# A change to a kernel

A Trainium2 kernel in raw Bass. Each change is traced through the code before it is run; then its result is given, and at the end why.

## The inputs

From the reference program:

~~~python
kernel_name = 'mk_xattn_ffn_d1_seqx_r2_e051e2'
~~~

The reference program's inputs, by name, type and shape:

~~~text
x: float32 [8, 224, 1024]
ctx_2048: float32 [8, 750, 1024]
itok_BxS_0_1023: int32 [8, 224]
L0_xattn_W_kvc: float32 [1024, 256]
L0_xattn_W_dq: float32 [1024, 384]
L0_xattn_W_uq: float32 [384, 2048]
L0_xattn_W_qr: float32 [384, 1024]
L0_xattn_W_uk: float32 [256, 2048]
L0_xattn_W_kr: float32 [256, 64]
L0_xattn_W_uv: float32 [256, 2048]
L0_xattn_W_o: float32 [2048, 1024]
L0_ffn_weight: float32 [1024, 1024]
L0_ffn_bias: float32 [1024]
~~~

## The kernel

This version passes the check below. Parts that the changes do not touch are left out, as marked.

~~~python
import math
import concourse.bass as bass
from concourse import mybir
from contextlib import ExitStack
B, LQ, D = 8, 224, 1024
LK = 750
H, HD = 16, 128
KVC, QC, R = 256, 384, 64
LOOKBACK = 8
NEG = -1e30
EPS = 1e-5
SCALE = 1.0 / math.sqrt(HD + R)
HALF = R // 2
T = B * LQ
NS = 4
N = T // NS
BPS = B // NS
W = LOOKBACK + 1
QT_ = 14
TK = QT_ * W
NT = N // QT_
TPB = LQ // QT_
PAIRS = H // 2
PQ = PAIRS * QT_
HQ = H * QT_
KD, KC, KV = D // 128, QC // 128, KVC // 128
CK = 125
CPB = LK // CK
NC = BPS * CPB
PREFETCH = 7
ROWS = LK + 2
MEAN_ROW, MASKED_ROW = LK, LK + 1
KVR = KVC + R
TW = R + R + KVC + 1
GW = R + TW
GR = 8
AHEAD = 6
PT_LAG, LAG = 4, 5
UW = 512
WR = 4
U_DQ, U_PAIR, U_WO, U_FF = 0, 8, 40, 88
UNITS = 104
SPLIT_UNITS = U_FF
NORM = [(0, 1), (1, 2), (2, 4), (4, 6), (6, 8)]
NG = len(NORM)
G4 = 4
HALF_M = KD // 2
OUT_UNITS = [("value", n) for n in range(G4)]
# ... lines 49 to 53 left out
C_ID, C_BM = 0, 128
C_QC = C_BM + TK
C_QS = C_QC + LQ
C_KCS = C_QS + LQ
C_ONE = C_KCS + CPB * R
C_W750 = C_ONE + 128
CW = C_W750 + 1
P_PERM, P_E14 = 0, 128
P_J = P_E14 + TK
P_BASE = P_J + 1
PW = P_BASE + NS * NT
# ... lines 65 to 87 left out
def program(nc, x, ctx, seg, kvc, kvct, kr, dq, uq, uk, qr, uv, wo, ff, ffn, bias, cst, pre, out):
    f32, f32r, i32 = mybir.dt.float32, mybir.dt.float32r, mybir.dt.int32
    ALU, ACT, AX = mybir.AluOpType, mybir.ActivationFunctionType, mybir.AxisListType
    ds = bass.ds
    table = nc.dram_tensor("key_table", (BPS * ROWS, TW), f32).ap()
    ctx_ = ExitStack()
    with ctx_:
        def sb(name, shape, dt=f32):
            return ctx_.enter_context(nc.sbuf_tensor(name, shape, dt))
        def sem(name):
            return ctx_.enter_context(nc.semaphore(name))
        with nc.sbuf_tensor("big_split", [128, KV * H * N + PAIRS * N], f32r) as BIG_R:
            pass
        BIG = sb("big", [128, KV * H * N + PAIRS * N])
        SPL = sb("split", [128, 2 * KD * N], f32r)
        X = sb("x_sb", [128, KD, N])
        QCS = sb("qc_split", [128, 2, KC, N], f32r)
        G = sb("gathered", [128, GR, GW])
        KT = sb("keys_t", [128, 2, 4 * TK])
        SOFT = sb("soft", [128, 2 * HQ + 4 * 2 * TK + 2 * HQ])
        WRAW = sb("w_raw", [128, WR, UW])
        WHI = sb("w_high", [128, WR, UW], f32r)
        WLO = sb("w_low", [128, WR, UW], f32r)
        KVW = sb("kv_weights", [128, 2, KD, KVR], f32r)
        C = sb("consts", [128, CW])
        PERM = sb("perm", [128, 128], f32r)
        ROW = sb("row", [128, 2, TW])
        RT = sb("row_rope_tmp", [128, 2, 2, R])
        IDX = sb("idx", [128, NS * NT], i32)
        IDXR = sb("idx_ring", [128, GR], i32)
        BIAS = sb("bias_sb", [128, KD])
        ALPHA, ALPHA2 = sb("alpha", [128, KD]), sb("alpha2", [128, KD])
        eps = sb("eps", [128, 1])
        PS = ctx_.enter_context(nc.psum_tensor("ps", [128, 8, 512], f32))
        QKV = BIG[:, 0:KV * H * N].rearrange("p (d h n) -> p d h n", d=KV, h=H)
        QKV2 = BIG[:, 0:KV * H * N].rearrange("p (e n) -> p e n", n=N)
        QR = BIG[:, KV * H * N:].rearrange("p (a n) -> p a n", a=PAIRS)
        CRAW = BIG[:, 0:4 * KD * CK].rearrange("p (b k n) -> p b (k n)", b=4, k=KD)
        o = 4 * KD * CK
        CEN = BIG[:, o:o + KD * N].rearrange("p (k n) -> p k n", k=KD)
        SQ = BIG[:, o + KD * N:o + 2 * KD * N].rearrange("p (k n) -> p k n", k=KD)
        XN = SQ
        o += 2 * KD * N
        CSPL = BIG_R[:, o:o + 3 * 2 * KD * CK].rearrange("p (b s n) -> p b s n", b=3, s=2)
        FF_ROWS = [X[:, :, :].rearrange("p k n -> p (k n)")[:, D * i:D * (i + 1)] for i in range(3)]
        FF_ROWS += [WRAW[:, 2 * i:2 * i + 2, :].rearrange("p b n -> p (b n)") for i in range(2)]
        Y = SPL[:, :].rearrange("p (s k n) -> p s k n", s=2, k=KD)
        NOPE = SPL[:, 0:4 * N].rearrange("p (b s n) -> p b s n", b=2, s=2)
        RSP = SPL[:, 4 * N:6 * N].rearrange("p (s n) -> p s n", s=2)
        ATT = SPL[:, :].rearrange("p (b s j n) -> p b s j n", b=2, s=2, j=G4)
        CS = BIG_R[:, KV * H * N:].rearrange("p (b s d n) -> p b s d n", b=2, s=2, d=KV)
        o = 4 * KD * CK
        PRE, SEG_I, SEG_F = BIG[:, o:o + PW], BIG[0:QT_, o + 384:o + 512].bitcast(i32), BIG[0:QT_, o + 512:o + 640]
        IDX_TMP = [BIG[0:TK, o + 640 + 128 * i:o + 768 + 128 * i] for i in range(4)]
        o += 1152
        KVC_F, KVC_T = BIG[:, o:o + KD * KVC], BIG[:, o + KD * KVC:o + KD * KVC + KV * D]
        KR_F = BIG[:, o + KD * KVC + KV * D:o + KD * KVC + KV * D + KV * R]
        o += KD * KVC + KV * D + KV * R
        FF_ROWS += [BIG[:, o:o + D], KVC_T[:, 0:D], KVC_T[:, D:2 * D]]
        RSTD, VE = SOFT[:, 0:N], SOFT[:, N:2 * N]
        TMP = SOFT[:, 2 * N:4 * N].rearrange("p (b n) -> p b n", b=2)
        SSB = SOFT[:, 0:2 * HQ].rearrange("p (b n) -> p b n", b=2)
        SM = SOFT[:, 2 * HQ:2 * HQ + 8 * TK].rearrange("p (b e n) -> p b e n", b=4, e=2)
        PT = SOFT[:, 2 * HQ + 8 * TK:].rearrange("p (b n) -> p b n", b=2)
        STAT = sb("stat", [128, 4, 2, 2])
        SMAX, SSUM = STAT[:, :, 0, :], STAT[:, :, 1, :]
        IDENT, BM = C[:, C_ID:C_ID + 128], C[0:PQ, C_BM:C_BM + TK]
        ONES = C[:, C_ONE:C_ONE + 128]
        def psn(bank):
            return PS[:, bank, 0:N]
# ... lines 158 to 162 left out
        g_dma = [sem(f"g_dma{i}") for i in range(GR)]
        row_dma = [sem(f"row_dma{i}") for i in range(2)]
        mean_dma, masked_dma = sem("mean_dma"), sem("masked_dma")
        credit = {}
        def csem(name, slots, owner):
            s_ = sem(name)
            credit[name] = (s_, slots, owner)
            return s_
        names = ("idx_seg idx_mm idx_chain idx_ready fold_mm w0_hi w0_lo perm_ready alpha_abs alpha_ready clear masked_set "
                 "ctx_hi ctx_lo tab_mm mean_ev mean_clear  "
                 "w_hi w_lo "
                 "ln_sum ln_part ln_mean_mm ln_sub ln_sq ln_sqsum ln_var_mm ln_ve ln_std ln_inv ln_n1 ln_n2 y_hi y_lo "
                 "qc_mm qc_f qc_hi qc_lo nope_hi nope_lo abs_mm rp_hi rp_lo swap_mm "
                 "idx_copied kt_mm sm_max sm_exp sm_rec sm_norm "
                 "cs_hi cs_lo att_hi ff_ab").split()
        S = {n_: sem(n_) for n_ in names}
        row_kv, row_rt, row_sum = csem("row_kv", 2, "act"), csem("row_rt", 2, "dve"), csem("row_sum", 2, "pool")
        mean_mm = csem("mean_mm", 1, "pe")
        w_used, w_sgn = csem("w_used", WR, "pe"), csem("w_sgn", WR, "dve")
        ln_rstd = csem("ln_rstd", 1, "dve")
        abs_even, abs_odd = csem("abs_even", 1, "act"), csem("abs_odd", 1, "dve")
        rope_t1, rope_t2, rope_ev = csem("rope_t1", 1, "dve"), csem("rope_t2", 1, "dve"), csem("rope_ev", 1, "pool")
        kt_ev, s_ev, sm_mask = csem("kt_ev", 1, "act"), csem("s_ev", 2, "act"), csem("sm_mask", 2, "dve")
        pt_ev, pv_ev = csem("pt_ev", 1, "act"), csem("pv_ev", 2, "dve")
        s_mm, st_mm, pt_mm, pv_mm = csem("s_mm", 2, "pe"), csem("st_mm", 2, "pe"), csem("pt_mm", 4, "pe"), csem("pv_mm", GR, "pe")
        att_lo, x_add = csem("att_lo", 2, "dve"), csem("x_add", 4, "dve")
        ff_t = csem("ff_t", 5, "dve")
        ff_add = csem("ff_add", 1, "pool")
        credit["out_dma"] = (out_dma, 32, "sp")
        def value_unit(n):
            return U_WO + OUT_UNITS.index(("value", n))
        def used(s, u):
            return s * UNITS + (u + 1 + WR)
        def give_credits(eng, who):
            for s_, slots, owner in credit.values():
                if owner == who:
                    eng.sem_inc(s_, slots)
        block = ctx_.enter_context(nc.Block())
        def steps(eng, step, s, last):
            for i in range(GR):
                step(s, i, i)
            with eng.Fori(1, NT // GR) as k:
                for r in range(GR):
                    step(s, k * GR + r, r)
            for i in range(NT, last):
                step(s, i, i % GR)
        def has(i, lag):
            return not isinstance(i, int) or 0 <= i - lag < NT
        @block.sync
        def _(sp):
# ... lines 213 to 218 left out
            def ctx_load(n, slot):
                sp.dma_start(CRAW[:, slot, :], ctx[ds(n, 1), :, :].rearrange("a p n -> (a p) n")).then_inc(ctx_dma[slot], 16)
            ctx_load(0, 0)
            ctx_load(1, 1)
# ... lines 223 to 228 left out
            sp.dma_start(BIAS[:, :], bias).then_inc(const_dma, 16)
            ctx_load(3, 3)
            def xn_load(n):
                for h in range(2):
                    sp.dma_start(XN[:, HALF_M * h:HALF_M * (h + 1), :].rearrange("p k n -> p (k n)"),
                                 x[ds(n, 1), :, HALF_M * N * h:HALF_M * N * (h + 1)].rearrange("a p n -> (a p) n")).then_inc(xn_dma, 16)
            sp.wait_ge(S["alpha_ready"], 1)
            xn_load(0)
            for c in range(4, PREFETCH):
                sp.wait_ge(S["ctx_lo"], c - 3)
                ctx_load(c, c - 4)
            def unit(s, u, slot, src, width):
                if isinstance(u, int) and u < WR:
                    sp.wait_ge(w_sgn, s * 16 + u + 1)
                elif isinstance(u, int) and u >= U_FF + WR:
                    sp.wait_ge(w_sgn, s * 16 + (u - U_FF) + 1)
                else:
                    sp.wait_ge(S["w_lo"], s * SPLIT_UNITS + u - WR + 1)
                sp.dma_start(WRAW[:, slot, 0:width], src).then_inc(w_dma[slot], 16)
            with sp.Fori(0, NS) as s:
                for c in range(PREFETCH, NC):
                    sp.wait_ge(S["ctx_lo"], s * NC + c - 3)
                    ctx_load(s * NC + c, c % 4)
                    if c == PREFETCH:
                        sp.wait_ge(out_dma, (s + 1) * 32)
                    if c < PREFETCH + 2:
                        part = slice(HALF_M * (c - PREFETCH) * N, HALF_M * (c - PREFETCH + 1) * N)
                        sp.dma_start(X[:, :, :].rearrange("p k n -> p (k n)")[:, part],
                                     x[ds(s, 1), :, part].rearrange("a p n -> (a p) n")).then_inc(x_dma, 16)
                for u in range(U_PAIR):
                    unit(s, u, u % WR, dq[u], 3 * 128)
# ... lines 260 to 265 left out
                for v, (kind, n) in enumerate(OUT_UNITS):
                    unit(s, U_WO + v, v % WR, *((uv[n], 256) if kind == "value" else (wo[n], 512)))
                for v in range(2 * KD):
                    unit(s, U_FF + v, v % WR, ff[v], 512)
                    if v == 3:
                        sp.wait_ge(S["cs_lo"], (s + 1) * (H + 1))
                        for c in range(4):
                            ctx_load(s * NC + (NC + c), c)
                for c in range(4, PREFETCH):
                    sp.wait_ge(S["ctx_lo"], s * NC + (NC + c - 3))
                    ctx_load(s * NC + (NC + c), c - 4)
                sp.wait_ge(S["ln_sqsum"], s * 2 + 2)
                xn_load(s + 1)
                for h in range(2):
                    sp.wait_ge(ff_add, s * KD + (HALF_M * (h + 1) + 1))
                    part = slice(HALF_M * h * N, HALF_M * (h + 1) * N)
                    sp.dma_start(out[ds(s, 1), :, part].rearrange("a p n -> (a p) n"),
                                 X[:, :, :].rearrange("p k n -> p (k n)")[:, part]).then_inc(out_dma, 16)
            sp.wait_ge(out_dma, 32 + 32 * NS)
            sp.wait_ge(xn_dma, 32 * NS + 32)
            for c in range(4):
                sp.wait_ge(ctx_dma[c], 16 * NC // 4 * NS + (32 if c < PREFETCH - 4 else 16))
        @block.gpsimd
        def _(pool):
# ... lines 290 to 298 left out
            def low(s, u, slot, width):
                pool.wait_ge(S["w_hi"], s * SPLIT_UNITS + u + 1)
                pool.tensor_tensor(WLO[:, slot, 0:width], WRAW[:, slot, 0:width], WHI[:, slot, 0:width].bitcast(f32),
                                   ALU.subtract).then_inc(S["w_lo"], 1)
            def gather(r):
                pool.indirect_dma_start(out=G[0:TK, r, R:GW], out_offset=None, in_=table,
                                        in_offset=bass.IndirectOffsetOnAxis(ap=IDXR[0:TK, r:r + 1], axis=0)).then_inc(g_dma[r], 16)
            def normalise(r, e):
                return pool.tensor_tensor(SM[0:PQ, r % 4, e, :], SM[0:PQ, r % 4, e, :],
                                          SSUM[0:PQ, r % 4, e:e + 1].to_broadcast([PQ, TK]), ALU.mult)
            def step(s, k, r):
                tile = s * NT + k * GR + r
                pool.wait_ge(pv_mm, tile + 1)
                pool.wait_ge(S["sm_rec"], tile - AHEAD + 1)
                normalise(r - AHEAD, 0)
                pool.tensor_copy(IDXR[0:TK, r:r + 1], IDX[0:TK, ds(tile, 1)]).then_inc(S["idx_copied"], 1)
                pool.wait_ge(S["idx_copied"], s * (NT - GR + 1) + k * GR + (r - GR + 2))
                normalise(r - AHEAD, 1).then_inc(S["sm_norm"], 1)
                gather(r)
            def finish(s, i):
                pool.wait_ge(S["sm_rec"], s * NT + i + 1)
                normalise(i, 0)
                normalise(i, 1).then_inc(S["sm_norm"], 1)
# ... lines 322 to 324 left out
            with pool.Fori(0, NS) as s:
                for c in range(NC):
# ... lines 327 to 338 left out
                    if t == 0:
                        pool.tensor_tensor(acc, kv, ROW[0:CK, e, R:R + 1].to_broadcast([CK, KVC]), ALU.add).then_inc(row_sum, 1)
                    else:
                        pool.wait_ge(row_sum, n + 2)
                        pool.tensor_tensor(acc, acc, kv, ALU.add).then_inc(row_sum, 1)
                    if c >= NC - 4:
                        low(s, c - (NC - 4), c - (NC - 4), 384)
                pool.memset(G[0:1, 2:4, R:3 * R], 0.0).then_inc(S["mean_clear"], 1)
                pool.memset(G[0:1, 2:4, GW - 1:GW], 0.0).then_inc(S["mean_clear"], 1)
                for u in range(4, 8):
                    low(s, u, u % WR, 384)
                pool.wait_ge(S["mean_clear"], s * 2 + 2)
                pool.wait_ge(S["mean_ev"], s + 1)
                low(s, 8, 0, 384)
                mean_rows = table.rearrange("(b r) w -> r b w", r=ROWS)[MEAN_ROW:MEAN_ROW + 1, :, :]
# ... lines 354 to 357 left out
                for p in range(PAIRS):
# ... lines 359 to 369 left out
                    pool.wait_ge(rope_t2, s * PAIRS + p + 2)
                    pool.tensor_tensor(QR[:, p, :], TMP[:, 0, :], TMP[:, 1, :], ALU.add).then_inc(rope_ev, 1)
                low(s, U_WO + 3, 3, 256)
                for i in range(GR - AHEAD):
                    finish(s, i)
                with pool.Fori(1, NT // GR) as k:
                    for r in range(GR):
                        step(s, k, r)
                for i in range(NT - AHEAD, NT):
                    finish(s, i)
                for v, (kind, n) in enumerate(OUT_UNITS):
                    if v >= WR:
                        low(s, U_WO + v, v % WR, 256 if kind == "value" else 512)
                for m in range(KD):
                    pool.wait_ge(S["ff_ab"], s * KD + m + 1)
                    pool.tensor_tensor(X[:, m, :], X[:, m, :], CEN[:, m, :], ALU.add).then_inc(ff_add, 1)
        @block.scalar
        def _(act):
            give_credits(act, "act")
            def high(s, u, slot, width):
                act.wait_ge(w_dma[slot], s * (UNITS // WR * 16) + (u // WR + 1) * 16)
                act.wait_ge(w_used, s * UNITS + u + 1)
                act.activation(WHI[:, slot, 0:width], WRAW[:, slot, 0:width], ACT.Copy).then_inc(S["w_hi"], 1)
            def high_in_pair(s, p, v, width):
                act.wait_ge(w_dma[v % WR], s * (UNITS // WR * 16) + p * 16 + (U_PAIR // WR + v // WR + 1) * 16)
                act.wait_ge(w_used, s * UNITS + p * 4 + (U_PAIR + v + 1))
                act.activation(WHI[:, v % WR, 0:width], WRAW[:, v % WR, 0:width], ACT.Copy).then_inc(S["w_hi"], 1)
            def norm_high(s, l, i):
                a, b = NORM[i]
                act.wait_ge(S["ln_sub"], s * (2 * NG) + NG * l + i + 1)
                act.activation(Y[:, 0, a:b, :], CEN[:, a:b, :], ACT.Copy).then_inc(S["y_hi"], 1)
            def norm_square(s, l):
                act.wait_ge(S["ln_sub"], s * (2 * NG) + NG * l + NG)
                act.activation(SQ[:, :, :], CEN[:, :, :], ACT.Square).then_inc(S["ln_sq"], 1)
            def norm_std(s, l):
                act.wait_ge(S["ln_var_mm"], s * 2 + l + 1)
                act.activation(TMP[:, 0, :], psn(3), ACT.Sqrt, bias=eps[:, :]).then_inc(S["ln_std"], 1)
                act.activation(VE, psn(3), ACT.Identity, bias=eps[:, :]).then_inc(S["ln_ve"], 1)
            def ctx_high(s, c):
                act.wait_ge(ctx_dma[c % 4], s * (16 * NC // 4) + (c // 4 + 1) * 16)
                if 3 <= c < NC:
                    act.wait_ge(S["tab_mm"], s * NC + c - 2)
                act.activation(CSPL[:, c % 3, 0, :], CRAW[:, c % 4, :], ACT.Copy).then_inc(S["ctx_hi"], 1)
            def store_rows(s, c):
                b, t = c // CPB, c % CPB
                act.wait_ge(row_sum, s * NC + c + 3)
                act.dma_start(table[b * ROWS + t * CK:b * ROWS + (t + 1) * CK, :], ROW[0:CK, c % 2, :]).then_inc(row_dma[c % 2], 16)
# ... lines 417 to 434 left out
            with act.Fori(0, NS) as s:
                for c in range(NC):
                    n, e = s * NC + c, c % 2
                    if c:
                        store_rows(s, c - 1)
                    act.wait_ge(S["tab_mm"], n + 1)
                    if c >= 2:
                        act.wait_ge(row_dma[e], s * (16 * NC // 2) + (c // 2) * 16)
                    act.wait_ge(row_sum, n + 1)
                    act.activation(ROW[0:CK, e, 2 * R:2 * R + KVC], PS[0:CK, 6 + e, 0:KVC], ACT.Copy).then_inc(row_kv, 1)
                    if c + 3 < NC:
                        ctx_high(s, c + 3)
                    if c == 4:
                        act.wait_ge(w_used, used(s, -1))
                        for i in range(3):
                            norm_high(s, 0, i)
                    if c == 5:
                        for i in range(3, NG):
                            norm_high(s, 0, i)
                    if c == 6:
                        norm_square(s, 0)
                    if c == 10:
                        norm_std(s, 0)
                    if c >= NC - 4:
                        high(s, c - (NC - 4), c - (NC - 4), 384)
                store_rows(s, NC - 1)
                high(s, 4, 0, 384)
                high(s, 5, 1, 384)
                high(s, 6, 2, 384)
                high(s, 7, 3, 384)
                act.wait_ge(mean_mm, s + 2)
                act.activation(G[0:1, 2:4, 3 * R:3 * R + KVC], PS[0:1, 7, :].rearrange("p (b n) -> p b n", b=BPS),
                               ACT.Copy).then_inc(S["mean_ev"], 1)
                for m in range(KC):
                    act.wait_ge(S["qc_f"], s * KC + m + 1)
                    act.activation(QCS[:, 0, m, :], TMP[:, m % 2, :], ACT.Copy).then_inc(S["qc_hi"], 1)
                    high(s, 8 + m, m % WR, 384)
                def pair(p, next_width):
                    high_in_pair(s, p, 3, 512)
                    for h in range(2):
                        act.wait_ge(w_used, s * UNITS + p * 4 + (U_PAIR + h + 1 + WR))
                        act.activation(NOPE[:, h, 0, :], psn(h), ACT.Copy).then_inc(S["nope_hi"], 1)
                        high_in_pair(s, p, 4 + h, next_width)
                    act.wait_ge(w_used, s * UNITS + p * 4 + (U_PAIR + 2 + 1 + WR))
                    act.activation(RSP[:, 0, :], psn(4), ACT.Copy).then_inc(S["rp_hi"], 1)
                    high_in_pair(s, p, 6, next_width)
                    act.wait_ge(S["abs_mm"], s * H + p * 2 + 1)
                    act.activation(QKV[:, :, ds(p, 1), :].rearrange("p d a n -> p d (a n)"), PS[:, 2:4, 0:N], ACT.Copy).then_inc(abs_even, 1)
# ... lines 483 to 512 left out
                def sum_high(n):
                    if n >= 2:
                        act.wait_ge(w_used, used(s, value_unit(n - 2)))
                    for part in ((0, 1), (1, 2)) if n == 0 else ((0, 2),):
                        d = slice(*part)
                        act.activation(CS[:, n % 2, 0, d, :], QKV[:, d, n, :], ACT.Copy).then_inc(S["cs_hi"], 1)
                sum_high(0)
                sum_high(1)
                for v, (kind, n) in enumerate(OUT_UNITS):
                    if kind == "value":
# ... lines 523 to 525 left out
                        act.wait_ge(w_used, used(s, U_WO + v))
                        act.activation(ATT[:, g % 2, 0, j, :], psn(n % 2), ACT.Copy).then_inc(S["att_hi"], 1)
                        if n + 2 < H:
                            sum_high(n + 2)
# ... lines 530 to 536 left out
                for c in range(3):
                    act.wait_ge(ctx_dma[c], s * (16 * NC // 4) + (16 * NC // 4 + 16))
                    act.activation(CSPL[:, c, 0, :], CRAW[:, c, :], ACT.Copy).then_inc(S["ctx_hi"], 1)
                norm_std(s, 1)
                for m in range(KD):
                    act.wait_ge(ff_t, s * KD + m + 6)
                    act.activation(CEN[:, m, :], CEN[:, m, :], ACT.Identity, bias=BIAS[:, m:m + 1],
                                   scale=ALPHA2[:, m:m + 1]).then_inc(S["ff_ab"], 1)
        @block.vector
        def _(dve):
# ... lines 547 to 552 left out
            def chain(ins):
                link[0] += 1
                ins.then_inc(S["idx_chain"], 1)
                dve.wait_ge(S["idx_chain"], link[0])
            chain(dve.tensor_copy(segf, segi))
            dve.tensor_scalar(segf, segf, -1.0, float(LK + LOOKBACK), ALU.max, ALU.min).then_inc(S["idx_seg"], 1)
            dve.wait_ge(S["w0_hi"], 1)
            chain(dve.tensor_tensor(KVW[:, 1, :, 0:KVC], KVC_F.rearrange("p (k n) -> p k n", k=KD),
                                    KVW[:, 0, :, 0:KVC].bitcast(f32), ALU.subtract))
            dve.wait_ge(S["w0_hi"], 2)
            dve.tensor_tensor(KVW[:, 1, :, KVC:KVR], PS[:, 0, :].rearrange("p (k n) -> p k n", k=KD),
                              KVW[:, 0, :, KVC:KVR].bitcast(f32), ALU.subtract).then_inc(S["w0_lo"], 1)
            def ctx_low(n, c):
                dve.wait_ge(S["ctx_hi"], n + 1)
                dve.tensor_tensor(CSPL[:, c % 3, 1, :], CRAW[:, c % 4, :], CSPL[:, c % 3, 0, :].bitcast(f32),
                                  ALU.subtract).then_inc(S["ctx_lo"], 1)
            for c in range(3):
                ctx_low(c, c)
            dve.wait_ge(S["idx_mm"], 1)
            chain(dve.tensor_scalar(a_, PS[0:TK, 1, 0:128], 0.0, None, ALU.is_ge))
            chain(dve.tensor_scalar(b_, PS[0:TK, 1, 0:128], float(LK - 1 + LOOKBACK), None, ALU.is_le))
            chain(dve.tensor_tensor(a_, a_, b_, ALU.mult))
            chain(dve.tensor_scalar(k_, PS[0:TK, 1, 0:128], PRE[0:TK, P_J:P_J + 1], None, ALU.subtract))
            chain(dve.tensor_scalar(b_, k_, 0.0, None, ALU.is_ge))
            chain(dve.tensor_scalar(m_, k_, float(LK - 1), None, ALU.is_le))
            chain(dve.tensor_tensor(b_, b_, m_, ALU.mult))
            chain(dve.scalar_tensor_tensor(out=b_, in0=k_, scalar=float(MASKED_ROW), in1=b_, op0=ALU.subtract, op1=ALU.mult))
            chain(dve.scalar_tensor_tensor(out=b_, in0=b_, scalar=float(MASKED_ROW - MEAN_ROW), in1=a_, op0=ALU.add, op1=ALU.mult))
            chain(dve.scalar_tensor_tensor(out=b_, in0=b_, scalar=float(MEAN_ROW), in1=PRE[0:TK, P_BASE:P_BASE + 128],
                                           op0=ALU.add, op1=ALU.add))
            dve.tensor_copy(IDX[0:TK, :], b_).then_inc(S["idx_ready"], 1)
            dve.wait_ge(const_dma, 16 * 2)
            dve.wait_ge(S["alpha_abs"], KD)
            dve.tensor_scalar(ALPHA2[:, :], ALPHA[:, :], 2.0 / D, None, ALU.mult).then_inc(S["alpha_ready"], 1)
            def norm_sum(s):
                dve.tensor_reduce(TMP[:, 0, :], XN.rearrange("p k n -> p n k"), AX.X, ALU.add).then_inc(S["ln_sum"], 1)
            def norm_center(s, l, i):
                a, b = NORM[i]
                if i == 0:
                    dve.wait_ge(S["ln_mean_mm"], s * 2 + l + 1)
                dve.tensor_tensor(CEN[:, a:b, :], (X if l else XN)[:, a:b, :], psn(2)[:, None, :].to_broadcast([128, b - a, N]),
                                  ALU.subtract).then_inc(S["ln_sub"], 1)
            def norm_low(s, l, i):
                a, b = NORM[i]
                dve.wait_ge(S["y_hi"], s * (2 * NG) + NG * l + i + 1)
                dve.tensor_tensor(Y[:, 1, a:b, :], CEN[:, a:b, :], Y[:, 0, a:b, :].bitcast(f32),
                                  ALU.subtract).then_inc(S["y_lo"], 1)
            def norm_sqsum(s, l):
                dve.wait_ge(S["ln_sq"], s * 2 + l + 1)
                dve.tensor_reduce(TMP[:, 1, :], SQ[:, :, :].rearrange("p k n -> p n k"), AX.X, ALU.add).then_inc(S["ln_sqsum"], 1)
            def norm_rstd(s, l, between=None):
                n = s * 2 + l
                dve.wait_ge(S["ln_std"], n + 1)
                dve.reciprocal(RSTD, TMP[:, 0, :]).then_inc(S["ln_inv"], 1)
                if between:
                    between(0)
                dve.wait_ge(S["ln_inv"], n + 1)
                dve.tensor_tensor(TMP[:, 1, :], RSTD, RSTD, ALU.mult).then_inc(S["ln_n1"], 1)
                if between:
                    between(1)
                dve.wait_ge(S["ln_n1"], n + 1)
                dve.wait_ge(S["ln_ve"], n + 1)
                dve.scalar_tensor_tensor(out=TMP[:, 1, :], in0=TMP[:, 1, :], scalar=-0.5, in1=VE, op0=ALU.mult,
                                         op1=ALU.mult).then_inc(S["ln_n2"], 1)
                dve.wait_ge(S["ln_n2"], n + 1)
                dve.scalar_tensor_tensor(out=RSTD, in0=TMP[:, 1, :], scalar=1.5, in1=RSTD, op0=ALU.add,
                                         op1=ALU.mult).then_inc(ln_rstd, 1)
            with dve.Fori(0, NS) as s:
                for c in range(NC):
# ... lines 622 to 627 left out
                                                PS[0:CK, 6 + e, KVC:KVR].rearrange("p (a n) -> p a n", a=2),
                                                cs[:, None, :].to_broadcast([CK, 2, HALF]), ALU.mult)
                    ins.then_inc(row_rt, 1)
                    if c + 3 < NC:
                        ctx_low(n + 3, c + 3)
                    if c == 1:
                        dve.wait_ge(xn_dma, s * 32 + 32)
                        norm_sum(s)
                    if c == 3:
                        dve.wait_ge(ff_add, s * KD + 1)
                    for i in {3: (0, 1, 2), 4: (3, 4)}.get(c, ()):
                        norm_center(s, 0, i)
                    for i in {5: (0, 1, 2), 6: (3, 4)}.get(c, ()):
                        norm_low(s, 0, i)
                    if c == 8:
                        norm_sqsum(s, 0)
                    if c == 11:
                        norm_rstd(s, 0)
                dve.wait_ge(ln_rstd, s * 2 + 2)
                for m in range(KC):
                    n = s * KC + m
                    if m < KC - 1:
                        dve.wait_ge(S["qc_mm"], s * (KC - 1) + m + 1)
                    else:
                        dve.wait_ge(w_used, used(s, U_PAIR - 1))
                    dve.tensor_tensor(TMP[:, m % 2, :], psn(4 + m), RSTD, ALU.mult).then_inc(S["qc_f"], 1)
                    dve.wait_ge(S["qc_hi"], n + 1)
                    dve.tensor_tensor(QCS[:, 1, m, :], TMP[:, m % 2, :], QCS[:, 0, m, :].bitcast(f32),
                                      ALU.subtract).then_inc(S["qc_lo"], 1)
                with dve.Fori(0, PAIRS) as p:
                    for h in range(2):
                        n = s * H + p * 2 + h
                        dve.wait_ge(S["nope_hi"], n + 1)
                        dve.tensor_tensor(NOPE[:, h, 1, :], psn(h), NOPE[:, h, 0, :].bitcast(f32),
                                          ALU.subtract).then_inc(S["nope_lo"], 1)
                    n = s * PAIRS + p
                    dve.wait_ge(S["rp_hi"], n + 1)
                    dve.tensor_tensor(RSP[:, 1, :], psn(4), RSP[:, 0, :].bitcast(f32), ALU.subtract).then_inc(S["rp_lo"], 1)
                    dve.wait_ge(rope_ev, n + 1)
                    rep = [128, BPS, LQ]
# ... lines 668 to 674 left out
                def step(s, i, r):
                    n, q = s * NT + i, r
                    if has(i, 0):
# ... lines 678 to 680 left out
                        dve.tensor_tensor(sm, PS[0:PQ, 3 + q % 2, 0:2 * TK].rearrange("p (e n) -> p e n", e=2),
                                          BM[:, None, :].to_broadcast([PQ, 2, TK]), ALU.add).then_inc(sm_mask, 1)
                        dve.wait_ge(sm_mask, n + 3)
                        dve.tensor_reduce(SMAX[0:PQ, q % 4, :], sm, AX.X, ALU.min).then_inc(S["sm_max"], 1)
# ... lines 685 to 694 left out
                def sum_low(n):
                    for part in ((0, 1), (1, 2)) if n == 0 else ((0, 2),):
                        d = slice(*part)
                        dve.wait_ge(S["cs_hi"], s * (H + 1) + n + part[1])
                        dve.tensor_tensor(CS[:, n % 2, 1, d, :], QKV[:, d, n, :], CS[:, n % 2, 0, d, :].bitcast(f32),
                                          ALU.subtract).then_inc(S["cs_lo"], 1)
                dve.wait_ge(pv_ev, s * NT + NT + 2)
                sum_low(0)
                sum_low(1)
                for v, (kind, i) in enumerate(OUT_UNITS):
                    if kind == "value":
                        g, j = i // G4, i % G4
                        dve.wait_ge(S["att_hi"], s * H + i + 1)
                        dve.tensor_tensor(ATT[:, g % 2, 1, j, :], psn(i % 2), ATT[:, g % 2, 0, j, :].bitcast(f32),
                                          ALU.subtract).then_inc(att_lo, 1)
                        if i + 2 < H:
                            sum_low(i + 2)
                    else:
# ... lines 713 to 715 left out
                        if last_group and m == KD - 1:
                            dve.wait_ge(S["ln_part"], s * (KD - 1) + KD - 2)
                            dve.tensor_tensor(TMP[:, 0, :], TMP[:, 0, :], X[:, m, :], ALU.add).then_inc(S["ln_part"], 1)
                        if i == 0:
                            dve.wait_ge(x_dma, s * 32 + 32)
# ... lines 721 to 723 left out
                        if last_group and m == KD - 1:
                            dve.wait_ge(S["ln_part"], s * (KD - 1) + KD - 1)
                            dve.tensor_tensor(TMP[:, 0, :], TMP[:, 0, :], psn(4 + m % 4), ALU.add).then_inc(S["ln_sum"], 1)
                        dve.tensor_tensor(X[:, m, :], X[:, m, :], psn(4 + m % 4), ALU.add).then_inc(x_add, 1)
                        if last_group and 0 < m < KD - 1:
                            dve.wait_ge(x_add, n + 5)
                            if m > 1:
                                dve.wait_ge(S["ln_part"], s * (KD - 1) + m - 1)
                            dve.tensor_tensor(TMP[:, 0, :], X[:, 0, :] if m == 1 else TMP[:, 0, :], X[:, m, :],
                                              ALU.add).then_inc(S["ln_part"], 1)
                dve.wait_ge(x_add, (s + 1) * (KD * H // G4) + 4)
                def signs(v):
                    dve.wait_ge(w_dma[v % WR], s * (UNITS // WR * 16) + ((U_FF + v) // WR + 1) * 16)
                    dve.wait_ge(w_used, s * UNITS + U_FF + v + 1)
                    dve.tensor_scalar(WHI[:, v % WR, :], WRAW[:, v % WR, :], 0.0, 0.5, ALU.is_ge, ALU.subtract).then_inc(w_sgn, 1)
                signs(0)
                norm_center(s, 1, 0)
                norm_center(s, 1, 1)
                norm_low(s, 1, 0)
                signs(1)
                norm_center(s, 1, 2)
                norm_low(s, 1, 1)
                norm_center(s, 1, 3)
                norm_low(s, 1, 2)
                signs(2)
                signs(3)
                norm_center(s, 1, 4)
                norm_low(s, 1, 3)
                signs(4)
                norm_low(s, 1, 4)
                signs(5)
                signs(6)
                signs(7)
                signs(8)
                norm_sqsum(s, 1)
                for v in range(9, 12):
                    signs(v)
                ctx_low(s * NC + NC, 0)
                signs(12)
                ctx_low(s * NC + NC + 1, 1)
                signs(13)
                ctx_low(s * NC + NC + 2, 2)
                norm_rstd(s, 1, lambda i: signs(14 + i))
                dve.wait_ge(ln_rstd, s * 2 + 3)
                for m in range(KD):
                    n = s * KD + m
                    h = m // HALF_M
                    dve.wait_ge(w_used, used(s, U_FF + KD * (h + 1) - 1))
                    dve.tensor_tensor(CEN[:, m, :], psn(4 * (1 - h) + m % 4), RSTD, ALU.mult).then_inc(ff_t, 1)
        @block.tensor
        def _(pe):
            give_credits(pe, "pe")
            pe.wait_ge(fold_dma, 16 * 2)
            for m in range(KD):
                for k in range(KV):
                    last = pe.matmul(PS[:, 0, R * m:R * (m + 1)], KVC_T[:, D * k + 128 * m:D * k + 128 * (m + 1)],
                                     KR_F[:, R * k:R * (k + 1)], start=(k == 0), stop=(k == KV - 1))
            last.then_inc(S["fold_mm"], 1)
            pe.wait_ge(S["idx_seg"], 1)
# ... lines 783 to 785 left out
            def three(out_, whi, wlo, xhi, xlo, first, final):
                pe.matmul(out_, whi, xhi, start=first, stop=False)
                pe.matmul(out_, whi, xlo, start=False, stop=False)
                return pe.matmul(out_, wlo, xhi, start=False, stop=final)
            def w_tile(slot, t):
                return WHI[:, slot, 128 * t:128 * (t + 1)], WLO[:, slot, 128 * t:128 * (t + 1)]
            with pe.Fori(0, NS) as s:
                pe.wait_ge(ff_t, s * KD + 1)
                for c in range(NC):
                    n, e = s * NC + c, c % 2
                    pe.wait_ge(S["ctx_lo"], n + 1)
                    pe.wait_ge(row_rt, n + 1)
                    pe.wait_ge(row_kv, n + 1)
                    for k in range(KD):
                        hi, lo = (CSPL[:, c % 3, z, CK * k:CK * (k + 1)] for z in range(2))
                        last = three(PS[0:CK, 6 + e, 0:KVR], hi, lo, KVW[:, 0, k, :], KVW[:, 1, k, :], k == 0, k == KD - 1)
                    last.then_inc(S["tab_mm"], 1)
                    if c == 9:
                        pe.wait_ge(S["ln_sqsum"], s * 2 + 1)
                        pe.matmul(psn(3), ONES, TMP[:, 1, :], start=True, stop=True).then_inc(S["ln_var_mm"], 1)
                    if c == 3:
                        pe.wait_ge(S["ln_sum"], s * 2 + 1)
                        pe.matmul(psn(2), ONES, TMP[:, 0, :], start=True, stop=True).then_inc(S["ln_mean_mm"], 1)
                    if c == 1:
                        pe.wait_ge(const_dma, 16 * 2)
                        pe.wait_ge(S["perm_ready"], 1)
                for m in range(KC):
                    for k in range(KD):
                        t = m * KD + k
                        u, v = t // 3, t % 3
# ... lines 816 to 831 left out
                    def unit_ready(v):
                        pe.wait_ge(S["w_lo"], s * SPLIT_UNITS + p * 4 + (U_PAIR + v + 1))
                    def up(bank, slot):
                        for k in range(KC):
                            if k == KC - 1 and slot == 0:
                                pe.wait_ge(S["qc_lo"], s * KC + KC)
                            hi, lo = w_tile(slot, k)
                            last = three(psn(bank), hi, lo, QCS[:, 0, k, :], QCS[:, 1, k, :], k == 0, k == KC - 1)
                        return last
                    def absorb(h, bank):
                        pe.wait_ge(S["nope_lo"], s * H + p * 2 + h + 1)
                        for d in range(KV):
                            hi, lo = w_tile(3, 2 * h + d)
                            last = three(psn(bank + d), hi, lo, NOPE[:, h, 0, :], NOPE[:, h, 1, :], True, True)
                        return last
# ... lines 847 to 862 left out
                def step(s, i, r):
                    tile = s * NT + i
                    if has(i, 0):
                        pe.wait_ge(g_dma[r], s * (NT // GR * 16) + (i // GR + 1) * 16 if isinstance(i, int) else gd(s, i, r))
                        pe.wait_ge(kt_ev, tile + 1)
                        for w, col in enumerate((0, R, 3 * R, 3 * R + 128)):
# ... lines 869 to 909 left out
                def gd(s, i, r):
                    return s * (NT // GR * 16) + (i - r) * 2 + 16
                steps(pe, step, s, NT + LAG)
                for v, (kind, i) in enumerate(OUT_UNITS):
                    slot = v % WR
                    pe.wait_ge(S["w_lo"], s * SPLIT_UNITS + U_WO + v + 1)
                    if kind == "value":
                        pe.wait_ge(S["cs_lo"], s * (H + 1) + (i + 2 if i else 1))
                        pe.wait_ge(att_lo, s * H + i + 1)
                        for d in range(KV):
                            if i == 0 and d == 1:
                                pe.wait_ge(S["cs_lo"], s * (H + 1) + 2)
                            hi, lo = w_tile(slot, d)
                            last = three(psn(i % 2), hi, lo, CS[:, i % 2, 0, d, :], CS[:, i % 2, 1, d, :], d == 0, d == KV - 1)
                    else:
                        g, m = i // KD, i % KD
                        pe.wait_ge(x_add, s * (KD * H // G4) + i + 1)
                        for j in range(G4):
                            if m == 0:
                                pe.wait_ge(att_lo, s * H + G4 * g + j + 3)
                            hi, lo = w_tile(slot, j)
                            last = three(psn(4 + m % 4), hi, lo, ATT[:, g % 2, 0, j, :], ATT[:, g % 2, 1, j, :], j == 0, j == G4 - 1)
                    last.then_inc(w_used, 1)
                pe.wait_ge(S["ln_sum"], s * 2 + 2)
                pe.matmul(psn(2), ONES, TMP[:, 0, :], start=True, stop=True).then_inc(S["ln_mean_mm"], 1)
                for h in range(2):
                    for k in range(KD):
                        v = KD * h + k
                        if v == KD:
                            pe.wait_ge(S["ln_sqsum"], s * 2 + 2)
                            pe.matmul(psn(3), ONES, TMP[:, 1, :], start=True, stop=True).then_inc(S["ln_var_mm"], 1)
                        pe.wait_ge(w_sgn, s * 16 + v + 5)
                        group = [i for i, (a, _) in enumerate(NORM) if a == k and h == 0]
                        for i in group:
                            pe.wait_ge(S["y_hi"], s * (2 * NG) + (NG + i + 1))
                        order = [(j, part) for j in range(HALF_M) for part in range(2)] if h else [
                            (j, part) for part in range(2) for j in range(HALF_M)]
                        for j, part in order:
                            hi, _ = w_tile(v % WR, j)
                            if group and part == 1 and j == 0:
                                pe.wait_ge(S["y_lo"], s * (2 * NG) + (NG + group[0] + 1))
                            if h and k == 0 and j == HALF_M - 1 and part == 0:
                                pe.wait_ge(S["ln_ve"], s * 2 + 2)
                            last = pe.matmul(psn(4 * (1 - h) + j), hi, Y[:, part, k, :], start=(k == 0 and part == 0),
                                             stop=(k == KD - 1 and part == 1))
                        last.then_inc(w_used, 1)
def kernel(**inputs):
# ... lines 957 to 960 left out
    def blocks(w, kd, nd):
        return w.reshape(kd, 128, nd, 128).transpose(2, 1, 0, 3)
# ... lines 963 to 988 left out
    for name, v in lay.items():
        v = np.ascontiguousarray(v)
        arrays[f"in_{name}"] = v
        args.append(nc.dram_tensor(f"in_{name}", v.shape, mybir.dt.from_np(v.dtype), kind="ExternalInput").ap())
    out = nc.dram_tensor("out_t", (NS, 128, KD * N), mybir.dt.float32, kind="ExternalOutput").ap()
# ... lines 994 to 998 left out
~~~

## The check

Each version is built for the chip and then run in the instruction-level simulator with its race detector on. The run must end, and the outputs must be finite and agree with the reference within bounds. A version can fail by a data race, a semaphore race, a deadlock, NaN or inf, wrong values, a read of memory that it has not written, or a refusal by the build. The simulator fills memory that was never written with NaN and refuses most reads of bytes that still belong to an earlier tile.

## Change 1, to the kernel above

~~~diff
--- before.py
+++ after.py
@@ -174,7 +174,7 @@
                  "ln_sum ln_part ln_mean_mm ln_sub ln_sq ln_sqsum ln_var_mm ln_ve ln_std ln_inv ln_n1 ln_n2 y_hi y_lo "
                  "qc_mm qc_f qc_hi qc_lo nope_hi nope_lo abs_mm rp_hi rp_lo swap_mm "
                  "idx_copied kt_mm sm_max sm_exp sm_rec sm_norm "
-                 "cs_hi cs_lo att_hi ff_ab").split()
+                 "cs_hi cs_lo att_hi ff_ab ff_add_last").split()
         S = {n_: sem(n_) for n_ in names}
         row_kv, row_rt, row_sum = csem("row_kv", 2, "act"), csem("row_rt", 2, "dve"), csem("row_sum", 2, "pool")
         mean_mm = csem("mean_mm", 1, "pe")
@@ -277,7 +277,10 @@
                 sp.wait_ge(S["ln_sqsum"], s * 2 + 2)
                 xn_load(s + 1)
                 for h in range(2):
-                    sp.wait_ge(ff_add, s * KD + (HALF_M * (h + 1) + 1))
+                    if h == 0:
+                        sp.wait_ge(ff_add, (s + 1) * HALF_M + 1)
+                    else:
+                        sp.wait_ge(S["ff_add_last"], (s + 1) * HALF_M)
                     part = slice(HALF_M * h * N, HALF_M * (h + 1) * N)
                     sp.dma_start(out[ds(s, 1), :, part].rearrange("a p n -> (a p) n"),
                                  X[:, :, :].rearrange("p k n -> p (k n)")[:, part]).then_inc(out_dma, 16)
@@ -380,7 +383,11 @@
                 for v, (kind, n) in enumerate(OUT_UNITS):
                     if v >= WR:
                         low(s, U_WO + v, v % WR, 256 if kind == "value" else 512)
-                for m in range(KD):
+                for c in range(3):
+                    pool.wait_ge(S["ctx_hi"], s * NC + (NC + c + 1))
+                    pool.tensor_tensor(CSPL[:, c, 1, :], CRAW[:, c, :], CSPL[:, c, 0, :].bitcast(f32),
+                                       ALU.subtract).then_inc(S["ctx_lo"], 1)
+                for m in range(HALF_M):
                     pool.wait_ge(S["ff_ab"], s * KD + m + 1)
                     pool.tensor_tensor(X[:, m, :], X[:, m, :], CEN[:, m, :], ALU.add).then_inc(ff_add, 1)
         @block.scalar
@@ -444,16 +451,15 @@
                     act.activation(ROW[0:CK, e, 2 * R:2 * R + KVC], PS[0:CK, 6 + e, 0:KVC], ACT.Copy).then_inc(row_kv, 1)
                     if c + 3 < NC:
                         ctx_high(s, c + 3)
-                    if c == 4:
+                    if c == 5:
                         act.wait_ge(w_used, used(s, -1))
                         for i in range(3):
                             norm_high(s, 0, i)
-                    if c == 5:
+                    if c == 6:
                         for i in range(3, NG):
                             norm_high(s, 0, i)
-                    if c == 6:
                         norm_square(s, 0)
-                    if c == 10:
+                    if c == 11:
                         norm_std(s, 0)
                     if c >= NC - 4:
                         high(s, c - (NC - 4), c - (NC - 4), 384)
@@ -634,10 +640,10 @@
                         dve.wait_ge(xn_dma, s * 32 + 32)
                         norm_sum(s)
                     if c == 3:
-                        dve.wait_ge(ff_add, s * KD + 1)
-                    for i in {3: (0, 1, 2), 4: (3, 4)}.get(c, ()):
+                        dve.wait_ge(ff_add, s * HALF_M + 1)
+                    for i in {4: (0, 1, 2), 5: (3, 4)}.get(c, ()):
                         norm_center(s, 0, i)
-                    for i in {5: (0, 1, 2), 6: (3, 4)}.get(c, ()):
+                    for i in {6: (0, 1, 2), 7: (3, 4)}.get(c, ()):
                         norm_low(s, 0, i)
                     if c == 8:
                         norm_sqsum(s, 0)
@@ -756,13 +762,8 @@
                 signs(7)
                 signs(8)
                 norm_sqsum(s, 1)
-                for v in range(9, 12):
+                for v in range(9, 14):
                     signs(v)
-                ctx_low(s * NC + NC, 0)
-                signs(12)
-                ctx_low(s * NC + NC + 1, 1)
-                signs(13)
-                ctx_low(s * NC + NC + 2, 2)
                 norm_rstd(s, 1, lambda i: signs(14 + i))
                 dve.wait_ge(ln_rstd, s * 2 + 3)
                 for m in range(KD):
@@ -770,6 +771,9 @@
                     h = m // HALF_M
                     dve.wait_ge(w_used, used(s, U_FF + KD * (h + 1) - 1))
                     dve.tensor_tensor(CEN[:, m, :], psn(4 * (1 - h) + m % 4), RSTD, ALU.mult).then_inc(ff_t, 1)
+                for m in range(HALF_M, KD):
+                    dve.wait_ge(S["ff_ab"], s * KD + m + 1)
+                    dve.tensor_tensor(X[:, m, :], X[:, m, :], CEN[:, m, :], ALU.add).then_inc(S["ff_add_last"], 1)
         @block.tensor
         def _(pe):
             give_credits(pe, "pe")
@@ -800,10 +804,10 @@
                         hi, lo = (CSPL[:, c % 3, z, CK * k:CK * (k + 1)] for z in range(2))
                         last = three(PS[0:CK, 6 + e, 0:KVR], hi, lo, KVW[:, 0, k, :], KVW[:, 1, k, :], k == 0, k == KD - 1)
                     last.then_inc(S["tab_mm"], 1)
-                    if c == 9:
+                    if c == 10:
                         pe.wait_ge(S["ln_sqsum"], s * 2 + 1)
                         pe.matmul(psn(3), ONES, TMP[:, 1, :], start=True, stop=True).then_inc(S["ln_var_mm"], 1)
-                    if c == 3:
+                    if c == 4:
                         pe.wait_ge(S["ln_sum"], s * 2 + 1)
                         pe.matmul(psn(2), ONES, TMP[:, 0, :], start=True, stop=True).then_inc(S["ln_mean_mm"], 1)
                     if c == 1:
@@ -935,7 +939,7 @@
                 for h in range(2):
                     for k in range(KD):
                         v = KD * h + k
-                        if v == KD:
+                        if v == KD - 1:
                             pe.wait_ge(S["ln_sqsum"], s * 2 + 2)
                             pe.matmul(psn(3), ONES, TMP[:, 1, :], start=True, stop=True).then_inc(S["ln_var_mm"], 1)
                         pe.wait_ge(w_sgn, s * 16 + v + 5)
~~~

### Trace

1. The diff in order.
   - `names` gains `ff_add_last`, a plain semaphore starting at 0.
   - sync: the store of the first half of X waits `ff_add` at `(s + 1) * HALF_M + 1`; the second half waits `ff_add_last` at `(s + 1) * HALF_M`.
   - gpsimd: three subtractions into `CSPL[:, c, 1, :]`, each incrementing `S["ctx_lo"]`; the final X adds shrink to m = 0..3.
   - scalar: `norm_high` moves to c = 5 and 6, `norm_square` stays at 6, `norm_std` moves to 11.
   - vector: the `ff_add` wait is rescaled; `norm_center` moves to c = 4, 5 and `norm_low` to 6, 7; three `ctx_low` calls leave the tail; X adds for m = 4..7 are appended.
   - tensor: the layer-0 mean matmul (bank 2) moves to c = 4 and the variance matmul (bank 3) to c = 10; the layer-1 variance matmul moves from v = 8 to v = 7.

2. `ff_add` counts. `csem("ff_add", 1, "pool")` starts it with one credit, and now 4 increments come per s. After s = 0 it is 5; sync waits for 4 + 1 = 5. After s = 3 it is 17; sync waits for 17. Vector waits `s * HALF_M + 1`: 1, 5, 9, 13, meaning all earlier gpsimd adds. `ff_add_last` gives 4 per s and sync waits 4, 8, 12, 16. The counts agree.

3. Are X and CEN safe with the adds split? Vector waits `S["ff_ab"]` at `s * KD + m + 1` for m = 4..7, so scalar's in-place write of CEN[m] is done. X[m] was last written by vector under `x_add`, and `dve.wait_ge(x_add, (s + 1) * (KD * H // G4) + 4)` stands before the second norm. The next write of CEN is `norm_center` at c = 4. Gpsimd's reads of m = 0..3 are covered by the `ff_add` wait at c = 3; the reads of m = 4..7 are vector's own earlier instructions, covered by its wait for `ln_mean_mm`, which PE gives only after `ln_sum` from vector's later `norm_sum`. The output DMA of the second half waits `ff_add_last`. This closes.

4. Could the new tail adds deadlock? Vector issues all eight `ff_t` multiplications first, waiting inside that loop only on `w_used`. Scalar waits `ff_t` at `s * KD + m + 6`; with 5 credits that is m + 1 multiplications. Scalar therefore reaches m = 7 without needing a tail add, and the adds run.

5. Layer-0 norm inside the c loop.
   - Vector c = 4 waits `ln_mean_mm`; PE issues that matmul after its c = 4 table matmuls, which need `row_rt` and `row_kv` only through c = 2.
   - Scalar c = 5 needs three `ln_sub`, given at vector c = 4. Vector c = 6 needs three `y_hi`, given at scalar c = 5.
   - Scalar c = 6 needs all five `ln_sub`, given by vector c = 5. Vector c = 7 needs `y_hi` 5, given at scalar c = 6; vector c = 8 needs `ln_sq`, given there too.
   - PE c = 10 needs `ln_sqsum`, given by vector c = 8. Scalar c = 11 needs `ln_var_mm` from PE c = 10; vector c = 11 needs `ln_std` from scalar c = 11.
   
   No cycle appears in the printed lines. TMP[:, 0] is written at c = 1, read by PE at c = 4 and overwritten by scalar at c = 11, behind the norm chain. The table matmuls use banks 6 and 7 while banks 2 and 3 hold the sums, so no bank is shared.

6. Layer-1 variance at v = 7. PE waits `ln_sqsum`, which vector produces after `signs(8)`. `signs(8)` waits `w_used` at `U_FF + 9`; with 4 credits that is v = 0..4 done. PE has issued v = 0..6 by then, so there is no cycle. Half h = 0 accumulates in banks 4..7, and bank 3 is first written by h = 1 behind the `ln_ve` wait. This closes.

7. Are the moved gpsimd subtractions safe in memory? `BIG_R` offset o = 4000 + 7168 = 11168, so the lo slots are 12168..13168, 14168..15168 and 16168..17168, overlapping QKV (to 14336) and CS (from 14336). Scalar's hi copies wait on `ctx_dma`; sync issued those loads after `cs_lo` reached `(s + 1) * (H + 1)`, so vector's QKV reads are done. Scalar's `att_hi` waited on `w_used` for every value unit, so PE's CS reads are done. Gpsimd inherits this through `ctx_hi`. Its wait values at s = 0 are 13, 14, 15; `ctx_hi` is 3 + 9 = 12 after the c loop, then 13, 14, 15. Operands are SBUF with an f32r output, the same form as `low`. Memory placement is fine.

8. Who increments `ctx_lo` now? Vector gives 3 before the loop and 9 per s (`if c + 3 < NC`); gpsimd gives 3 at the tail of each s. All were vector's before, so one in-order queue produced the whole sequence. At the turn from s = 0 to s = 1 the value is 12, and gpsimd should supply 13, 14, 15, after which vector's `ctx_low` for c = 3 supplies 16. Is gpsimd's 14 or 15 ordered before vector's c = 3 increment?

9. The chain backward from vector's increment at s = 1, c = 0:
   - It waits `S["ctx_hi"]` at 16, given by scalar `ctx_high(1, 3)`.
   - That waits `ctx_dma[3]`, loaded earlier, and `S["tab_mm"]` at 12 + 3 - 2 = 13.
   - PE gives `tab_mm` 13 after `pe.wait_ge(S["ctx_lo"], 13)`, which needs only gpsimd's c = 0 subtraction.
   - Scalar's other wait there, `row_sum` at 13, asks with two credits for 11 old row sums.
   - Vector's tail adds wait on scalar's `ff_ab`, and its `ff_add` wait comes only at c = 3.
   
   Gpsimd's c = 1 and c = 2 subtractions are on no link of this chain. Lines 622 to 627 are left out, partly hiding vector's row step; the printed links contain no such edge.

10. The consequence. PE at s = 1, c = 1 waits `S["ctx_lo"]` at 14. Gpsimd's c = 1 increment can meet it, or vector's c = 3 increment on top of 13. In the second case PE would read `CSPL[:, 1, 1, :]` before gpsimd wrote it. Sync's waits for 14 and 15 before reloading CRAW[1] and CRAW[2] have the same ambiguity. The Trainium skill describes the engines as independent streams ordered only by semaphores, so gpsimd's likely earlier timing does not order it against vector.

11. Weighing. Counts, banks, the norm shift and the X split all close. The open fault is `ctx_lo`, with two producers whose increments are unordered at the boundary between iterations. In an ordinary run gpsimd probably finishes long before, so values would come out right and no hang is expected; a detector that follows ordering should object at s = 1, c = 0 or 1. The data race on CSPL follows from that ambiguous wait. The forecast is a semaphore race on `ctx_lo`.

Verdict before the run: it fails with a semaphore race (chance of passing: 14 in 100).

### Result

The version failed with a semaphore race.

~~~text
SemaphoreRace: DVE (I-2578) increments semaphore 142:ctx_lo from 15 to 16 and is not ordered after SP (I-5972)'s wait for it >= 14, which can be met by Pool (I-1361) (incremented it to 14) and also by this update: on hardware the wait may pass after either.
~~~

## Trying a fix

Steps 8 to 10 found it: DVE's 15-to-16 update is the next iteration's first `ctx_low`, Pool's 14 is its c = 1 tail subtraction, and SP's wait is the c = 5 reload. Vector must wait for all three Pool increments first, protecting PE's waits too.

~~~diff
--- before.py
+++ after.py
@@ -636,4 +636,6 @@
                     ins.then_inc(row_rt, 1)
                     if c + 3 < NC:
+                        if c == 0:
+                            dve.wait_ge(S["ctx_lo"], s * NC + 3)
                         ctx_low(n + 3, c + 3)
                     if c == 1:
~~~

The wait asks for 3, 15, 27 and 39, exactly the counts before vector's first increment in each iteration, so that update follows Pool's three. Pool's subtractions need scalar's copies and earlier loads, nothing from vector's next iteration, so no cycle appears. In the other direction, Pool follows vector through `cs_lo`, the loads and `ctx_hi`. The remaining risk is a second fault behind left-out lines or in the shifted norm. Chance of passing: 86 in 100.

The patched version passed the check.

The pass confirms that vector's single wait on `ctx_lo` orders its increments after Pool's at each turn. It cures the fault; the version was not run on a chip. It gives up a possible overlap: vector's first `ctx_low` of an iteration, and its work queued behind it, cannot run before Pool's last subtraction ends. At s = 0 the wait is met by vector's own prelude. No other printed place needs the same mend.

## Why change 1 failed

An increment that a wait for at least a count does not count, but that could meet it in place of a counted one, must be ordered after that wait, or after the increments that it does count. Vector's was neither.

Before the change vector's single queue made every increment of `ctx_lo`.

Engines are ordered only by semaphores, so a chip could reload `CRAW` slot 1 under gpsimd's read, or let PE read an unwritten `CSPL` half. That needs gpsimd to be late (not run).

The trace in hindsight. The forecast was right. Steps 8 and 9 decided it, and step 10 names sync's wait for 14, the one in the message. A sentence of step 6 is false as written, "bank 3 is first written by h = 1": the layer-1 variance matmul writes `psn(3)` at v = 7, before that. Its conclusion stands, because the `ln_ve` wait follows scalar's read of that bank. Step 9 rested on lines 622 to 627, which are left out; the message confirms that no ordering stands there. The `CSPL` data race of step 11 was not reported by name; the patched version removes its cause too, since PE's waits for the three chunks can no longer be met by vector's next increment.

To carry over. When some of a semaphore's increments move to another engine, check at each hand-over, in both directions, that the first increment of the engine that takes over is ordered after the other engine's last ones, or after every wait that it must not meet. If neither holds, let the engine that takes over wait for those increments first, or give the moved increments a counter of their own.
